# A change to a kernel

A Trainium2 kernel in raw Bass. Each change is traced through the code before it is run; then its result is given, and at the end why.

## The inputs

The reference program's inputs, by name, type and shape:

~~~text
x: float32 [6250, 512]
src: int32 [100000]
dst: int32 [100000]
L0_gnn_W: float32 [512, 512]
L0_gnn_b: float32 [512]
L0_mix_w_qkv: float32 [512, 1536]
L0_mix_w_out: float32 [512, 512]
L0_mix_b_out: float32 [512]
L0_ffn_router_w: float32 [512, 8]
L0_ffn_w1: float32 [8, 512, 256]
L0_ffn_b1: float32 [8, 256]
L0_ffn_w2: float32 [8, 256, 512]
L0_ffn_b2: float32 [8, 512]
L0_ffn_gamma: float32 [8, 512]
L0_ffn_beta: float32 [8, 512]
~~~

## The kernel

This version passes the check below. Parts that the changes do not touch are left out, as marked.

~~~python
from contextlib import ExitStack
import concourse.bass as bass
from concourse import mybir
FP32 = mybir.dt.float32
FP32R = mybir.dt.float32r
BF16 = mybir.dt.bfloat16
I32 = mybir.dt.int32
U32 = mybir.dt.uint32
ALU = mybir.AluOpType
ACT = mybir.ActivationFunctionType
P = 128
N = 6250
D = 512
E = 100000
C = D // P
HEAD = 64
HEADS = D // HEAD
NX = 8
# ... lines 19 to 23 left out
NT = 50
REAL = -(-N // P)
LAST = N - (REAL - 1) * P
WINDOWS = REAL
PAIR = 2 * P
BLOCKS = -(-E // PAIR)
BG = -(-BLOCKS // P)
STEPS = 8
TURNS = -(-(BLOCKS + WINDOWS - 1) // STEPS)
T = TURNS * STEPS
SLOTS = 2 * STEPS
SPLIT = (0, 1, 3, 4, 5, 7)
TILE_SPLIT = len(SPLIT) // 2
MB = 106
# ... lines 38 to 61 left out
        self.eng, self.sem, self.n = eng, sem, 0
# ... lines 63 to 65 left out
    def add(self, ins):
        ins.then_inc(self.sem, 1)
        self.n = self.n + 1
# ... lines 69 to 76 left out
def tile_of(x, t):
    return x[:, bass.ds(t, 1), :].rearrange("p a n -> p (a n)")
def flat(v):
    return v.rearrange("p a b -> p (a b)")
def build(nc, x, src, dst, gW, gb, wqkv, wout, bout, rw, w1, b1, w2, b2, gamma, beta, out):
    with ExitStack() as ctx:
        uid = [0]
        retired = []
        def stage(run, words, *args):
            own = []
            def sem(name):
                uid[0] += 1
                own.append(nc.alloc_semaphore(name=f"{name}_{uid[0]}"))
                return own[-1]
            uid[0] += 1
            with nc.sbuf_tensor(f"scratch_{uid[0]}", [P, words], FP32) as scratch:
                run(nc, sem, d, k, X, Mem(scratch, words), *args)
            for s in retired:
                nc.release_semaphore(s)
            retired[:] = own
            if run is not combine:
                for s in own:
                    nc.gpsimd.sem_clear(s)
        def dram(name, shape, dt=FP32):
            return nc.dram_tensor(name, shape, dt, kind="Internal").ap()
        d = dict(
# ... lines 103 to 107 left out
            xs=dram("xs_scratch", (MB * P, D)),
            ys=dram("ys_scratch", (MB * P, D)),
        )
        big = ctx.enter_context(nc.sbuf_tensor("big", [P, NT * D], FP32))
        X = big[:, :].rearrange("p (t n) -> p t n", n=D)
        KEPT, LATE = 3912, 1264
        keep = Mem(ctx.enter_context(nc.sbuf_tensor("kept", [P, KEPT], FP32)), KEPT)
        k = dict(
            ident=keep.take(P), tri=keep.take(P), ones=keep.take(P), bd=keep.take(P), iota=keep.take(P),
            pidx=keep.take(1), eps=keep.take(1), epsm=keep.take(1), epsz=keep.take(1),
            rowmask=keep.take(NT), stats=keep.take(NT, 6), rstd=keep.take(NT), nmr=keep.take(NT),
            sdeg=keep.take(NT), dinv=keep.take(NT), small=keep.take(8, NT),
# ... lines 120 to 126 stand in the diff
            M1=late.take(NT, NX), M2=late.take(NT, NX), v12=late.take(NT, 2),
            pos=late.take(2, NT, dt=I32), gate=late.take(2, NT),
            expert=late.take(MB, dt=I32), wr=late.take(C, NX),
# ... lines 130 to 134 left out
def prepare(nc, sem, d, k, X, keep, banks, x, src, dst, gW, bout):
    W = keep.take(C, D)
    boutb = keep.take(D)
    xn = [keep.take(D) for _ in range(2)]
    xT = [keep.take(C, P) for _ in range(2)]
    xb = [keep.take(D) for _ in range(2)]
    nat_i = keep.take(BG, PAIR, dt=I32)
    nat_s = keep.take(BG, PAIR)
    nat_d = keep.take(BG, PAIR)
    dT = keep.take(2, BG * P, dt=I32)
    dT2 = keep.take(2, BG * P, dt=I32)
# ... lines 146 to 154 stand in the diff
    onehot = keep.take(BG, T)
    spread = keep.take(2, P)
# ... lines 157 to 164 stand in the diff
    s_iota, s_const = sem("iotas_made"), sem("constants_made")
    s_natd, s_dTp = sem("dst_converted"), sem("dst_transposed")
    s_var, s_sq, s_ln = sem("variances"), sem("std_done"), sem("ln_ready")
    s_xn, s_T, s_xT, s_h, s_hs = sem("xn_made"), sem("xn_transposed"), sem("xT_copied"), sem("h_made"), sem("h_kept")
    s_xb = sem("xb_made")
    s_xTst = [sem(f"xT_stored{u}") for u in range(2)]
# ... lines 171 to 256 stand in the diff
            nc.vector.memset(nat_i, -1).then_inc(s_edges0, 1)
            nc.vector.memset(nat_s.bitcast(I32), 0).then_inc(s_edges0, 1)
            nc.vector.memset(X[:, REAL - 1:NT, :], 0.0).then_inc(s_xz, 1)
            nc.vector.memset(zero, 0.0).then_inc(s_z, 1)
# ... lines 261 to 267 left out
            link(nc.vector.memset(k["bd"][0:HEAD, 0:HEAD], 1.0))
            link(nc.vector.memset(k["bd"][HEAD:P, HEAD:P], 1.0))
            dve.wait_ge(s_iota, 2)
# ... lines 271 to 277 stand in the diff
            dve.sem_inc(s_const, 1)
            dve.wait_ge(s_dst, 48)
            nc.vector.tensor_copy(flat(nat_d), flat(nat_i)).then_inc(s_natd, 1)
            dve.wait_ge(s_dTp, 1)
            for half in range(2):
                link.add(nc.vector.tensor_copy(dT[:, half, :], banks[5 + half][:, :]))
            link.wait()
            link(nc.vector.tensor_single_scalar(flat(dT2), flat(dT), P.bit_length() - 1, ALU.arith_shift_right))
# ... lines 286 to 331 stand in the diff
            pe.sem_inc(s_h, 2)
            pe.sem_inc(s_hs, 2)
            for u in range(2):
                pe.sem_inc(s_xTst[u], 16)
                pe.sem_inc(s_xbst[u], 16)
            pe.wait_ge(s_const, 1)
            pe.wait_ge(s_natd, 1)
            for half in range(2):
                for g in range(BG):
                    last = nc.tensor.transpose(banks[5 + half][:, g * P:(g + 1) * P], nat_d[:, g, half * P:(half + 1) * P], k["ident"])
# ... lines 342 to 366 stand in the diff
        mix_in(nc, sem, d, k, X, keep, Mem(tensor, words, FP32R), banks, wqkv, wout, gb)
def mix_in(nc, sem, d, k, X, keep, rounded, banks, wqkv, wout, gb):
    A = keep.take(2 * C, D)
# ... lines 370 to 375 left out
    xT = keep.take(2, D)
# ... lines 377 to 379 left out
    zero = keep.take(P)
    keep.at = kvm
# ... lines 382 to 397 left out
    s_xT = [sem(f"xT_loaded{u}") for u in range(2)]
    s_K, s_kr, s_k, s_V, s_v, s_kv = (sem(n) for n in ("k_made", "k_read", "k_ready", "v_made", "v_ready", "kv_summed"))
    s_z, s_z1, s_rz = sem("zeros_ready"), sem("norm_read"), sem("norm_inverted")
    s_Z = sem("inverses_spread")
    s_bd, s_Mp, s_M = sem("kv_blocks_ready"), sem("m_made"), sem("m_kept")
    s_xp, s_xb = sem("xT_pair_loaded"), [sem(f"xb_loaded{u}") for u in range(2)]
# ... lines 404 to 410 left out
    with nc.Block() as block:
# ... lines 412 to 443 left out
        def _(pool):
            with pool.Fori(0, TURNS) as i:
                for slot in range(SLOTS):
                    if slot % STEPS == 0:
                        pool.wait_ge(s_idx, 2 * i + slot // STEPS + 1)
                    pool.wait_ge(s_agg, STEPS * i + slot // 2 + 1)
                    pool.sem_inc(s_pc, 1)
                    pool.indirect_dma_start(G[:, slot, :], None, d["h"],
                                            bass.IndirectOffsetOnAxis(ap=idx[:, slot:slot + 1], axis=0)).then_inc(s_g[slot], 16)
# ... lines 453 to 498 left out
                nc.vector.tensor_scalar(idx[:, half * STEPS:(half + 1) * STEPS], k["edge_src"][:, cols], 0.0, None, ALU.add).then_inc(s_idx, 1)
# ... lines 500 to 515 left out
            link(nc.vector.tensor_scalar(sel[:, C - 1, :], k["iota"][0:HEADS, :], float(HEAD), None, ALU.is_ge))
            for c in range(C):
                link(nc.vector.tensor_scalar(sel[:, c, :], sel[:, C - 1, :], 2.0 * c, k["pidx"][0:HEADS, :], ALU.add, ALU.is_equal))
# ... lines 519 to 536 left out
                            nc.vector.scalar_tensor_tensor(tile_of(X, t), gbb, k["sdeg"][:, bass.ds(t, 1)], tile_of(X, t), ALU.mult, ALU.add).then_inc(s_bg, 1)
# ... lines 538 to 584 left out
        def _(pe):
# ... lines 586 to 681 left out
                    for c in range(C):
                        last = nc.tensor.matmul(psO[u][:, :], eq[c // 2][:, c % 2, u * P:(u + 1) * P], M[:, c, :], start=c == 0, stop=c == C - 1)
                    last.then_inc(s_O, 1)
# ... lines 685 to 770 stand in the diff
    xm = [keep.take(D) for _ in range(V)]
    x2 = [keep.take(D) for _ in range(2)]
    xT = [keep.take(C, P) for _ in range(2)]
# ... lines 774 to 777 left out
    S = k["small"]
    psT, psL = banks[0:2], banks[2:4]
    s_w = sem("router_loaded")
    s_xm = [sem(f"xm_loaded{v}") for v in range(V)]
    s_g, s_x1, s_st, s_x1st = sem("gcn_ready"), sem("x1_made"), sem("stats_made"), sem("x1_stored")
    s_var, s_sq, s_ln = sem("variances"), sem("std_done"), sem("ln_ready")
    s_x2, s_T, s_xT, s_L, s_lg = (sem(n) for n in ("x2_made", "x2_transposed", "xT_copied", "logits_made", "logits_kept"))
    s_norm, s_gate, s_e = sem("x_normed"), sem("gate_gaps"), sem("gate_exps")
    s_c, s_ac, s_vc, s_vo = sem("vector_chain"), sem("act_ordered"), sem("choice_chain"), sem("vector_ordered")
    with nc.Block() as block:
        @block.sync
        def _(sp):
            for v in range(V):
                sp.dma_start(xm[v], d["xm"][v * P:(v + 1) * P, :]).then_inc(s_xm[v], 16)
            sp.dma_start(k["wr"], rw.rearrange("(c p) e -> p c e", p=P)).then_inc(s_w, 16)
            def store(t):
                sp.dma_start(d["x1"][bass.ds(t * P, P), :], tile_of(X, t)).then_inc(s_x1st, 16)
            with sp.Fori(0, NT // V - 1) as i:
                for v in range(V):
                    sp.wait_ge(s_x1, V * i + v + 1)
                    store(V * i + v)
                    sp.dma_start(xm[v], d["xm"][bass.ds((V * i + V + v) * P, P), :]).then_inc(s_xm[v], 16)
            for v in range(V):
                sp.wait_ge(s_x1, NT - V + v + 1)
                store(NT - V + v)
            sp.wait_ge(s_x1st, 16 * NT)
# ... lines 804 to 810 left out
                    nc.scalar.activation(g[v], tile_of(X, t), ACT.Relu, scale=k["dinv"][:, bass.ds(t, 1)]).then_inc(s_g, 1)
# ... lines 812 to 819 left out
                    nc.scalar.activation(x2[u], tile_of(X, t), ACT.Identity, bias=k["nmr"][:, bass.ds(t, 1)], scale=k["rstd"][:, bass.ds(t, 1)]).then_inc(s_x2, 1)
# ... lines 821 to 839 left out
                    nc.vector.bn_stats(k["stats"][:, bass.ds(t, 1), :].rearrange("p a s -> p (a s)"), tile_of(X, t)).then_inc(s_st, 1)
# ... lines 841 to 852 left out
                    nc.vector.tensor_scalar(tile_of(X, t), tile_of(X, t), k["rstd"][:, bass.ds(t, 1)], k["nmr"][:, bass.ds(t, 1)], ALU.mult, ALU.add).then_inc(s_norm, 1)
# ... lines 854 to 877 left out
                        then(nc.vector.tensor_scalar(M[:, bass.ds(t, 1), :].rearrange("p a e -> p (a e)"), k["iota"][:, 0:NX], ixf[u][:, m:m + 1],
                                                     k["rowmask"][:, bass.ds(t, 1)], ALU.is_equal, ALU.mult))
# ... lines 880 to 889 left out
        def _(pe):
            pe.sem_inc(s_T, 2)
            pe.sem_inc(s_L, 2)
            pe.sem_inc(s_lg, 2)
            pe.wait_ge(s_w, 16)
            with pe.Fori(0, NT // 2) as i:
                for u in range(2):
                    pe.wait_ge(s_x2, 2 * i + u + 1)
                    for c in range(C):
                        last = nc.tensor.transpose(psT[u][:, c * P:(c + 1) * P], x2[u][:, c * P:(c + 1) * P], k["ident"])
                    last.then_inc(s_T, 1)
                for u in range(2):
                    pe.wait_ge(s_xT, 2 * i + u + 1)
                    pe.wait_ge(s_lg, 2 * i + u + 1)
                    for c in range(C):
                        last = nc.tensor.matmul(psL[u][:, 0:NX], xT[u][:, c, :], k["wr"][:, c, :], start=c == 0, stop=c == C - 1)
                    last.then_inc(s_L, 1)
def dispatch(nc, sem, d, k, X, keep, banks):
# ... lines 908 to 911 left out
    slot = keep.take(2, NT)
    zeros = keep.take(NT)
    cnt, nb, binc, bexc, base = (keep.take(NX) for _ in range(5))
# ... lines 915 to 926 stand in the diff
            rank = banks[0][:, 0:NT * NX].rearrange("p (t e) -> p t e", e=NX)
            total = banks[1][:, 0:NT * NX].rearrange("p (t e) -> p t e", e=NX)
            for e in range(NX):
                link.add(nc.vector.tensor_tensor_scan(incl[:, :, e], total[:, :, e], zeros, 0.0, ALU.add, ALU.add))
            link.wait()
            link.add(nc.vector.tensor_tensor(pos, incl, rank, ALU.add))
            link(nc.vector.tensor_scalar(ni[:, 0, :], incl[:, NT - 1, :], float(P - 1), None, ALU.add))
            link.add(nc.vector.tensor_tensor(pos, pos, total, ALU.subtract))
# ... lines 935 to 940 stand in the diff
            for m, M in enumerate((k["M1"], k["M2"])):
                link(nc.vector.tensor_tensor(pick[:, m], M, pos, ALU.mult))
# ... lines 943 to 945 left out
            link(nc.vector.tensor_scalar(ex, k["iota"][:, 0:MB], bexc[:, 1:2], None, ALU.is_ge))
            for e in range(2, NX):
                link(nc.vector.scalar_tensor_tensor(ex, k["iota"][:, 0:MB], bexc[:, e:e + 1], ex, ALU.is_ge, ALU.add))
            link(nc.vector.tensor_copy(k["expert"], ex))
        @block.tensor
        def _(pe):
            pe.wait_ge(s_both, 1)
            nc.tensor.matmul(banks[0][:, 0:NT * NX], k["tri"], flat(both), start=True, stop=True)
            nc.tensor.matmul(banks[1][:, 0:NT * NX], k["ones"], flat(both), start=True, stop=True).then_inc(s_ps, 1)
# ... lines 955 to 960 stand in the diff
                    pool.indirect_dma_start(d["xs"], bass.IndirectOffsetOnAxis(ap=k["pos"][0:rows, m, t:t + 1], axis=0), X[0:rows, t, :], None).then_inc(s_out, 16)
            pool.wait_ge(s_out, 32 * REAL)
def experts(nc, sem, d, k, X, keep, banks, w1, b1, w2, b2, gamma, beta):
# ... lines 964 to 967 left out
    xs = [m.take(D) for _ in range(4)]
    xb = [m.take(D) for _ in range(4)]
    xsT, hb, hT, r, n, g, y = ([m.take(w) for _ in range(2)] for w in (D, F, F, D, D, D, D))
    st, mv, sd, rs, nm = ([m.take(w) for _ in range(2)] for w in (6, 2, 1, 1, 1))
    psX, psH, psG, psY = banks[0:2], banks[2:4], banks[4:6], banks[6:8]
# ... lines 973 to 975 left out
    s_T, s_xT, s_H, s_hb, s_G, s_hT, s_Y = (sem(n) for n in ("x_transposed", "xT_copied", "h_made", "h_biased", "h_transposed", "hT_copied", "y_made"))
    s_xb, s_r, s_v, s_sd, s_y, s_pc = (sem(n) for n in ("x_biased", "r_made", "var_made", "std_made", "y_ready", "pool_ordered"))
    s_st, s_rs, s_nm, s_n, s_g, s_vo = (sem(n) for n in ("stats_made", "rstd_made", "mean_scaled", "normed", "gamma_applied", "vector_ordered"))
    def pipeline(eng, turn, ahead, behind):
        lo, hi = 4 * -(-behind // 4), (MB - ahead) // 4 * 4
# ... lines 981 to 989 left out
    with nc.Block() as block:
        @block.sync
        def _(sp):
            sp.dma_start(flat(b1b), b1.rearrange("(o e) n -> o (e n)", o=1).broadcast_to([P, NX * F])).then_inc(s_bb, 16)
# ... lines 994 to 1089 left out
                        last = nc.tensor.transpose(psX[v][:, c * P:(c + 1) * P], xs[j][:, c * P:(c + 1) * P], k["ident"])
# ... lines 1091 to 1102 left out
                        last = nc.tensor.transpose(psG[v][:, c * P:(c + 1) * P], hb[v][:, c * P:(c + 1) * P], k["ident"])
# ... lines 1104 to 1149 left out
        def _(pool):
            for t in range(REAL):
                r = t % R
                if t >= R:
                    pool.wait_ge(s_o, t - R + 1)
                rows = P if t < REAL - 1 else LAST
                for j, (y, s) in enumerate(((y1, s_y1), (y2, s_y2))):
                    pool.indirect_dma_start(y[r][0:rows, :], None, d["ys"], bass.IndirectOffsetOnAxis(ap=k["pos"][0:rows, j, t:t + 1], axis=0)).then_inc(s[r], 16)
        @block.vector
        def _(dve):
            def tile(t, i, r, rows):
                dve.wait_ge(s_x1[r], 16 * i + 16)
                dve.wait_ge(s_y1[r], 16 * i + 16)
                nc.vector.scalar_tensor_tensor(o1[r][0:rows, :], y1[r][0:rows, :], k["gate"][0:rows, 0, bass.ds(t, 1)], x1[r][0:rows, :], ALU.mult, ALU.add).then_inc(s_o1, 1)
                dve.wait_ge(s_y2[r], 16 * i + 16)
                dve.wait_ge(s_o1, t + 1)
                dve.wait_ge(s_st[r], 16 * i + 16)
                nc.vector.scalar_tensor_tensor(o[r][0:rows, :], y2[r][0:rows, :], k["gate"][0:rows, 1, bass.ds(t, 1)], o1[r][0:rows, :], ALU.mult, ALU.add).then_inc(s_o, 1)
            for r in range(R):
                dve.sem_inc(s_st[r], 16)
            with dve.Fori(0, turns) as i:
                for r in range(R):
                    tile(R * i + r, i, r, P)
            tile(REAL - 1, turns, 0, LAST)
_INS = ["x", "src", "dst", "L0_gnn_W", "L0_gnn_b", "L0_mix_w_qkv", "L0_mix_w_out", "L0_mix_b_out", "L0_ffn_router_w",
        "L0_ffn_w1", "L0_ffn_b1", "L0_ffn_w2", "L0_ffn_b2", "L0_ffn_gamma", "L0_ffn_beta"]
def kernel(**inputs):
# ... lines 1177 to 1181 left out
    for name in _INS:
        a = np.ascontiguousarray(inputs[name])
        arrays[f"in_{name}"] = a
        args.append(nc.dram_tensor(f"in_{name}", a.shape, mybir.dt.from_np(a.dtype), kind="ExternalInput").ap())
    args.append(nc.dram_tensor("out_x", (N, D), FP32, kind="ExternalOutput").ap())
# ... lines 1187 to 1189 left out
~~~

## The check

Each version is built for the chip and then run in the instruction-level simulator with its race detector on. The run must end, and the outputs must be finite and agree with the reference within bounds. A version can fail by a data race, a semaphore race, a deadlock, NaN or inf, wrong values, a read of memory that it has not written, or a refusal by the build. The simulator fills memory that was never written with NaN and refuses most reads of bytes that still belong to an earlier tile.

## Change 1, to the kernel above

~~~diff
--- before.py
+++ after.py
@@ -120,7 +120,7 @@
             win=keep.take(T + STEPS, dt=I32), edge_src=keep.take(2 * (T + STEPS)), edge_dst=keep.take(2 * (T + STEPS)),
         )
         banks = [ctx.enter_context(nc.psum_tensor(f"bank{i}", [P, 512], FP32)) for i in range(8)]
-        stage(prepare, 22000, banks, x, src, dst, gW, bout)
+        stage(prepare, 23600, banks, x, src, dst, gW, bout)
         stage(mix, 11040, banks, wqkv, wout, gb)
         late = Mem(ctx.enter_context(nc.sbuf_tensor("late", [P, LATE], FP32)), LATE)
         k.update(
@@ -146,9 +146,9 @@
     lo = keep.take(2, BG * P, dt=BF16)
     hi = keep.take(2, BG * P, dt=BF16)
     HB = 16
-    onelo = [keep.take(HB, P, dt=BF16) for _ in range(2)]
-    onehi = [keep.take(HB, WINDOWS + 1, dt=BF16) for _ in range(2)]
-    iota_b = keep.take(P, dt=BF16)
+    onelo = [keep.take(P, HB, dt=BF16) for _ in range(2)]
+    onehi = [keep.take(WINDOWS + 1, HB, dt=BF16) for _ in range(2)]
+    iota_b = keep.take(P, HB, dt=BF16)
     iota_i = keep.take(T, dt=I32)
     iota_t = keep.take(T)
     zero = keep.take(D)
@@ -157,8 +157,15 @@
     block_of = keep.take(T)
     over_w = keep.take(T)
     S = k["small"]
-    LOADS = 6
-    per_load = (REAL - 1) // LOADS
+    L = keep.take(5, NT)
+    TURNS_X = NT // 2
+    GRAPH = -(-BLOCKS // HB) // 2
+    assert 2 * GRAPH + 1 >= -(-BLOCKS // HB) and 2 * GRAPH <= TURNS_X
+    STOPS = (0, 4, 8, GRAPH, 14, 16, 18, 20, TURNS_X - 1)
+    SCHEDULE = {14: 1, 16: 2, 18: 3, 20: 4}
+    X_LOADS = (0, 10, 18, 26, 34, 42, REAL - 1)
+    LOADS = len(X_LOADS) - 1
+    NORM = {4: 1, 8: 2, GRAPH: 3, 16: 4, 20: 5}
     s_x = [sem(f"x_loaded{i}") for i in range(LOADS + 1)]
     s_xz, s_edges0, s_w = sem("x_pad_zeroed"), sem("edges_padded"), sem("weights_loaded")
     s_src, s_dst = sem("src_loaded"), sem("dst_loaded")
@@ -171,86 +178,114 @@
     s_xbst = [sem(f"xb_stored{u}") for u in range(2)]
     s_lo, s_hist = sem("onehots_made"), sem("histogram_step")
     s_deg, s_sdeg, s_dinv = sem("degrees_done"), sem("sqrt_degree"), sem("dinv_made")
-    s_sc = [sem(f"h_scaled{u}") for u in range(2)]
-    s_hst, s_z, s_zst = sem("h_stored"), sem("zero_row"), sem("slots_zeroed")
+    s_sc, s_vo = sem("h_scaled"), sem("vector_ordered")
+    s_hst, s_z = sem("h_stored"), sem("zero_row")
     s_c, s_pe, s_sch = sem("vector_chain"), sem("schedule_products"), sem("schedule_tables")
     s_pc, s_ac = sem("pool_ordered"), sem("act_ordered")
     psT, psH, psD, psA, psB = banks[0:2], banks[2:4], banks[4], banks[5], banks[6]
-    x_rows = x
+    s_bout = sem("b_out_loaded")
     full = (BLOCKS - 1) // P * P
     rest = (E // PAIR) - full
     tail = E - (E // PAIR) * PAIR
+    def norm_tiles(n):
+        return slice(X_LOADS[n], X_LOADS[n + 1] if n < LOADS - 1 else NT)
+    def edges(eng, a, to, s):
+        g = full // P
+        eng.dma_start(to[:, 0:g, :], a[0:full * PAIR].rearrange("(g p j) -> p g j", p=P, j=PAIR)).then_inc(s, 16)
+        eng.dma_start(to[0:rest, g, :], a[full * PAIR:(full + rest) * PAIR].rearrange("(p j) -> p j", j=PAIR)).then_inc(s, 16)
+        eng.dma_start(to[rest:rest + 1, g, 0:tail], a[E - tail:E].rearrange("(p j) -> p j", p=1)).then_inc(s, 16)
+    def rows(eng, i):
+        a, b = X_LOADS[i], X_LOADS[i + 1]
+        eng.dma_start(X[:, a:b, :], x[a * P:b * P, :].rearrange("(t p) n -> p t n", p=P)).then_inc(s_x[i], 16)
     with nc.Block() as block:
         @block.sync
         def _(sp):
             sp.wait_ge(s_edges0, 2)
-            for a, to, s in ((dst, nat_i, s_dst), (src, nat_s.bitcast(I32), s_src)):
-                g = full // P
-                sp.dma_start(to[:, 0:g, :], a[0:full * PAIR].rearrange("(g p j) -> p g j", p=P, j=PAIR)).then_inc(s, 16)
-                sp.dma_start(to[0:rest, g, :], a[full * PAIR:(full + rest) * PAIR].rearrange("(p j) -> p j", j=PAIR)).then_inc(s, 16)
-                sp.dma_start(to[rest:rest + 1, g, 0:tail], a[E - tail:E].rearrange("(p j) -> p j", p=1)).then_inc(s, 16)
-            for i in range(LOADS):
-                a = i * per_load
-                sp.dma_start(X[:, a:a + per_load, :], x_rows[a * P:(a + per_load) * P, :].rearrange("(t p) n -> p t n", p=P)).then_inc(s_x[i], 16)
-            sp.wait_ge(s_xz, 1)
-            a = (REAL - 1) * P
-            sp.dma_start(X[0:96, REAL - 1, :], x_rows[a:a + 96, :]).then_inc(s_x[LOADS], 16)
-            sp.dma_start(X[96:LAST, REAL - 1, :], x_rows[a + 96:N, :]).then_inc(s_x[LOADS], 16)
+            edges(sp, dst, nat_i, s_dst)
+            rows(sp, 0)
             sp.dma_start(W, gW.rearrange("(c p) n -> p c n", p=P)).then_inc(s_w, 16)
-            sp.dma_start(boutb, bout.rearrange("(a n) -> a n", a=1).broadcast_to([P, D])).then_inc(s_w, 16)
-            sp.wait_ge(s_z, 1)
-            sp.dma_start(d["xs"].rearrange("(b p) n -> p b n", p=P), zero.unsqueeze(1).to_broadcast([P, MB, D])).then_inc(s_zst, 16)
-            with sp.Fori(0, NT // 2) as i:
+            sp.dma_start(boutb, bout.rearrange("(a n) -> a n", a=1).broadcast_to([P, D])).then_inc(s_bout, 16)
+            def stores(i):
                 for u in range(2):
                     sp.wait_ge(s_xb, 2 * i + u + 1)
                     sp.dma_start(d["xb"][bass.ds((2 * i + u) * P, P), :], xb[u]).then_inc(s_xbst[u], 16)
                     sp.wait_ge(s_xT, 2 * i + u + 1)
                     sp.dma_start(d["xnT"][bass.ds(2 * i + u, 1), :, :].rearrange("a p n -> p (a n)"), flat(xT[u])).then_inc(s_xTst[u], 16)
-            with sp.Fori(0, NT // 2) as i:
-                sp.wait_ge(s_sc[0], i + 1)
-                sp.wait_ge(s_sc[1], i + 1)
+            def store_h(i):
                 sp.dma_start(d["h"][bass.ds(i * 2 * P, 2 * P), :].rearrange("(t p) n -> p t n", p=P), X[:, bass.ds(2 * i, 2), :]).then_inc(s_hst, 16)
+            with sp.Fori(0, GRAPH + 1) as i:
+                stores(i)
+            with sp.Fori(GRAPH + 1, TURNS_X) as i:
+                stores(i)
+                sp.wait_ge(s_hs, 2 * i + 2)
+                store_h(i - 1)
+                sp.wait_ge(s_sc, 2 * i - 2 * GRAPH)
+                store_h(i - GRAPH - 1)
+            sp.wait_ge(s_hs, NT + 2)
+            store_h(TURNS_X - 1)
             for u in range(2):
-                sp.wait_ge(s_xTst[u], 16 * (NT // 2) + 16)
-                sp.wait_ge(s_xbst[u], 16 * (NT // 2) + 16)
-            sp.wait_ge(s_hst, 16 * (NT // 2))
-            sp.wait_ge(s_zst, 16)
+                sp.wait_ge(s_xTst[u], 16 * TURNS_X + 16)
+                sp.wait_ge(s_xbst[u], 16 * TURNS_X + 16)
+            sp.wait_ge(s_hst, 16 * TURNS_X)
         @block.gpsimd
         def _(pool):
             nc.gpsimd.iota(iota_i, [[1, T]], base=0, channel_multiplier=0).then_inc(s_iota, 1)
             nc.gpsimd.iota(dT[:, 0, 0:1], [[1, 1]], base=0, channel_multiplier=1).then_inc(s_iota, 1)
-            pool.wait_ge(s_w, 32)
-            pool.wait_ge(s_x[LOADS], 32)
-            for i in range(LOADS):
-                pool.wait_ge(s_x[i], 16)
-            pool.wait_ge(s_const, 1)
-            with pool.Fori(0, NT // 2) as i:
+            pool.wait_ge(s_bout, 16)
+            def biased(i):
                 for u in range(2):
                     pool.wait_ge(s_xbst[u], 16 * i + 16)
                     pool.sem_inc(s_pc, 1)
                     nc.gpsimd.tensor_tensor(xb[u], tile_of(X, 2 * i + u), boutb, ALU.add).then_inc(s_xb, 1)
+            for n in range(LOADS):
+                pool.wait_ge(s_x[n], 16)
+                with pool.Fori(X_LOADS[n] // 2, X_LOADS[n + 1] // 2) as i:
+                    biased(i)
+            pool.wait_ge(s_x[LOADS], 32)
+            biased(TURNS_X - 1)
         @block.scalar
         def _(act):
-            act.wait_ge(s_var, 1)
-            nc.scalar.activation(S[:, 0, :], S[:, 1, :], ACT.Sqrt, bias=k["eps"]).then_inc(s_sq, 1)
-            act.wait_ge(s_ln, 1)
-            with act.Fori(0, NT // 2) as i:
+            def std(n):
+                act.wait_ge(s_var, n + 1)
+                t = norm_tiles(n)
+                nc.scalar.activation(L[:, 0, t], L[:, 1, t], ACT.Sqrt, bias=k["eps"]).then_inc(s_sq, 1)
+                act.wait_ge(s_ln, n + 1)
+            def pair(i):
                 for u in range(2):
                     act.wait_ge(s_T, 2 * i + u + 1)
                     act.sem_inc(s_ac, 1)
                     nc.scalar.activation(xn[u], tile_of(X, 2 * i + u), ACT.Identity,
                                          bias=k["nmr"][:, bass.ds(2 * i + u, 1)], scale=k["rstd"][:, bass.ds(2 * i + u, 1)]).then_inc(s_xn, 1)
+                for u in range(2):
                     act.wait_ge(s_T, 2 * i + u + 3)
                     act.wait_ge(s_h, 2 * i + u + 1)
                     act.wait_ge(s_xTst[u], 16 * i + 16)
                     nc.scalar.copy(flat(xT[u]), psT[u][:, :]).then_inc(s_xT, 1)
-            act.wait_ge(s_deg, 1)
-            nc.scalar.activation(k["sdeg"], S[:, 2, :], ACT.Sqrt).then_inc(s_sdeg, 1)
-            act.wait_ge(s_dinv, 1)
-            act.wait_ge(s_hs, NT + 2)
-            with act.Fori(0, NT // 2) as i:
-                t = tile_of(X, 2 * i + 1)
-                nc.scalar.activation(t, t, ACT.Identity, scale=k["dinv"][:, bass.ds(2 * i + 1, 1)]).then_inc(s_sc[1], 1)
+            act.wait_ge(s_x[0], 16)
+            for i in range(1, LOADS):
+                rows(act, i)
+            act.wait_ge(s_xz, 1)
+            a = (REAL - 1) * P
+            act.dma_start(X[0:96, REAL - 1, :], x[a:a + 96, :]).then_inc(s_x[LOADS], 16)
+            act.dma_start(X[96:LAST, REAL - 1, :], x[a + 96:N, :]).then_inc(s_x[LOADS], 16)
+            act.wait_ge(s_edges0, 2)
+            edges(act, src, nat_s.bitcast(I32), s_src)
+            std(0)
+            pair(0)
+            for a, b in zip(STOPS[:-1], STOPS[1:]):
+                if a in NORM:
+                    std(NORM[a])
+                if a == GRAPH:
+                    act.wait_ge(s_deg, 1)
+                    nc.scalar.activation(k["sdeg"], S[:, 2, :], ACT.Sqrt).then_inc(s_sdeg, 1)
+                    act.wait_ge(s_dinv, 1)
+                    act.wait_ge(s_hs, 2 * GRAPH + 2)
+                with act.Fori(a, b) as i:
+                    pair(i + 1)
+                    if a >= GRAPH:
+                        for u in range(2):
+                            t = tile_of(X, 2 * i + u - 2 * GRAPH)
+                            nc.scalar.activation(t, t, ACT.Identity, scale=k["dinv"][:, bass.ds(2 * i + u - 2 * GRAPH, 1)]).then_inc(s_sc, 1)
         @block.vector
         def _(dve):
             link = Chain(dve, s_c)
@@ -271,7 +306,7 @@
             nc.vector.tensor_copy(k["iota"], iota_i[:, 0:P])
             nc.vector.tensor_copy(iota_t, iota_i)
             link(nc.vector.tensor_copy(k["pidx"], dT[:, 0, 0:1]))
-            nc.vector.tensor_copy(iota_b, k["iota"])
+            nc.vector.tensor_copy(iota_b, k["iota"].unsqueeze(2).to_broadcast([P, P, HB]))
             nc.vector.tensor_scalar(k["ident"], k["iota"], k["pidx"], None, ALU.is_equal)
             nc.vector.tensor_scalar(k["tri"], k["iota"], k["pidx"], None, ALU.is_gt)
             link(nc.vector.tensor_scalar(k["rowmask"][:, REAL - 1:REAL], k["pidx"], float(LAST), None, ALU.is_lt))
@@ -286,46 +321,62 @@
             link(nc.vector.tensor_copy(flat(hi), flat(dT2)))
             link(nc.vector.tensor_single_scalar(flat(dT2), flat(dT), P - 1, ALU.bitwise_and))
             link(nc.vector.tensor_copy(flat(lo), flat(dT2)))
-            for i in range(LOADS + 1):
-                dve.wait_ge(s_x[i], 16 if i < LOADS else 32)
-                for t in range(i * per_load, min((i + 1) * per_load, NT)):
-                    last = nc.vector.bn_stats(k["stats"][:, t, :], X[:, t, :])
+            def norm(n):
+                t = norm_tiles(n)
+                ln_stats(nc, link, k, L, t)
+                dve.sem_inc(s_var, 1)
+                dve.wait_ge(s_sq, n + 1)
+                ln_scales(nc, link, k, L, t)
+                dve.sem_inc(s_ln, 1)
+            def onehots(n, r, u):
+                dve.wait_ge(s_hist, n + 1)
+                nc.vector.tensor_tensor(onelo[u], lo[:, u, bass.ds(r * HB, HB)].unsqueeze(1).to_broadcast([P, P, HB]), iota_b, ALU.is_equal)
+                nc.vector.tensor_tensor(onehi[u], hi[:, u, bass.ds(r * HB, HB)].unsqueeze(1).to_broadcast([P, WINDOWS + 1, HB]),
+                                        iota_b[:, 0:WINDOWS + 1, :], ALU.is_equal).then_inc(s_lo, 1)
+            def keep_h(t, u, scaled):
+                dve.wait_ge(s_h, t + 3)
+                dve.wait_ge(s_xb, t + 1)
+                nc.vector.tensor_scalar(tile_of(X, t), psH[u][:, :], k["dinv"][:, bass.ds(t, 1)] if scaled else 1.0, None, ALU.mult).then_inc(s_hs, 1)
+            dve.wait_ge(s_x[0], 16)
+            for t in range(X_LOADS[1]):
+                last = nc.vector.bn_stats(k["stats"][:, t, :], X[:, t, :])
             link(last)
-            ln_stats(nc, link, k, S)
-            dve.sem_inc(s_var, 1)
-            dve.wait_ge(s_sq, 1)
-            ln_scales(nc, link, k, S)
-            dve.sem_inc(s_ln, 1)
-            with dve.Fori(0, NT // 2) as i:
-                for u in range(2):
-                    dve.wait_ge(s_hist, 2 * i + u + 1)
-                    nc.vector.tensor_tensor(
-                        onelo[u],
-                        lo[:, u, bass.ds(i * HB, HB)].unsqueeze(2).to_broadcast([P, HB, P]),
-                        iota_b.unsqueeze(1).to_broadcast([P, HB, P]),
-                        ALU.is_equal)
-                    nc.vector.tensor_tensor(
-                        onehi[u],
-                        hi[:, u, bass.ds(i * HB, HB)].unsqueeze(2).to_broadcast([P, HB, WINDOWS + 1]),
-                        iota_b[:, 0:WINDOWS + 1].unsqueeze(1).to_broadcast([P, HB, WINDOWS + 1]),
-                        ALU.is_equal).then_inc(s_lo, 1)
-                for u in range(2):
-                    dve.wait_ge(s_h, 2 * i + u + 3)
-                    dve.wait_ge(s_xb, 2 * i + u + 1)
-                    nc.vector.tensor_scalar(tile_of(X, 2 * i + u), psH[u][:, :], 1.0, None, ALU.mult).then_inc(s_hs, 1)
-            dve.wait_ge(s_hist, 3 + NT)
-            nc.vector.memset(S[:, 2, :], 1.0)
-            link(nc.vector.tensor_copy(S[:, 3, :], psD[:, 0:NT]))
-            link(nc.vector.tensor_scalar(S[:, 2, 0:WINDOWS], S[:, 3, 0:WINDOWS], 1.0, 1e-12, ALU.add, ALU.max))
-            dve.sem_inc(s_deg, 1)
-            dve.wait_ge(s_sdeg, 1)
-            link(nc.vector.reciprocal(k["dinv"], k["sdeg"]))
-            dve.sem_inc(s_dinv, 1)
-            dve.wait_ge(s_hs, NT + 2)
-            with dve.Fori(0, NT // 2) as i:
-                t = tile_of(X, 2 * i)
-                nc.vector.tensor_scalar(t, t, k["dinv"][:, bass.ds(2 * i, 1)], None, ALU.mult).then_inc(s_sc[0], 1)
-            schedule_vector(nc, dve, link, k, S, nat_s, nat_d, nat_i, iota_t, onehot, over_w, spread, block_of, banks, s_src, s_pe, s_sch)
+            norm(0)
+            for half in range(2):
+                onehots(half, 0, half)
+            for a, b in zip(STOPS[:-1], STOPS[1:]):
+                if a in NORM:
+                    dve.wait_ge(s_vo, 2 * a)
+                    norm(NORM[a])
+                if a == GRAPH:
+                    nc.vector.memset(S[:, 2, :], 1.0)
+                    dve.wait_ge(s_hist, 3 + 4 * GRAPH + 2)
+                    link(nc.vector.tensor_copy(S[:, 3, :], psD[:, 0:NT]))
+                    link(nc.vector.tensor_scalar(S[:, 2, 0:WINDOWS], S[:, 3, 0:WINDOWS], 1.0, 1e-12, ALU.add, ALU.max))
+                    dve.sem_inc(s_deg, 1)
+                    dve.wait_ge(s_sdeg, 1)
+                    link(nc.vector.reciprocal(k["dinv"], k["sdeg"]))
+                    dve.sem_inc(s_dinv, 1)
+                    schedule_vector(0, nc, dve, link, k, S, nat_s, nat_d, nat_i, iota_t, onehot, over_w, spread, block_of, banks, s_src, s_pe, s_sch)
+                if a in SCHEDULE:
+                    schedule_vector(SCHEDULE[a], nc, dve, link, k, S, nat_s, nat_d, nat_i, iota_t, onehot, over_w, spread, block_of, banks, s_src, s_pe, s_sch)
+                if 2 * a + X_LOADS[1] in X_LOADS[:-1]:
+                    n = X_LOADS.index(2 * a + X_LOADS[1])
+                    dve.wait_ge(s_x[n], 16)
+                    if n == LOADS - 1:
+                        dve.wait_ge(s_x[LOADS], 32)
+                with dve.Fori(a, b) as i:
+                    for u in range(2):
+                        if a < GRAPH:
+                            for half in range(2):
+                                onehots(4 * i + 2 * u + 2 + half, 2 * i + u + 1, half)
+                        keep_h(2 * i + u, u, a >= GRAPH)
+                    if a < 20:
+                        for u in range(2):
+                            nc.vector.bn_stats(k["stats"][:, bass.ds(2 * i + X_LOADS[1] + u, 1), :].rearrange("p a s -> p (a s)"), tile_of(X, 2 * i + X_LOADS[1] + u)).then_inc(s_vo, 1)
+            for u in range(2):
+                keep_h(NT - 2 + u, u, True)
+            schedule_vector(5, nc, dve, link, k, S, nat_s, nat_d, nat_i, iota_t, onehot, over_w, spread, block_of, banks, s_src, s_pe, s_sch)
         @block.tensor
         def _(pe):
             pe.sem_inc(s_T, 2)
@@ -342,25 +393,42 @@
             last.then_inc(s_dTp, 1)
             pe.wait_ge(s_z, 1)
             nc.tensor.matmul(psD[:, 0:WINDOWS + 1], zero[:, 0:P], zero[:, 0:WINDOWS + 1], start=True, stop=False).then_inc(s_hist, 2)
-            pe.wait_ge(s_w, 32)
-            with pe.Fori(0, NT // 2) as i:
-                for u in range(2):
-                    pe.wait_ge(s_xn, 2 * i + u + 1)
-                    for c in range(C):
-                        last = nc.tensor.transpose(psT[u][:, c * P:(c + 1) * P], xn[u][:, c * P:(c + 1) * P], k["ident"])
-                    last.then_inc(s_T, 1)
-                for u in range(2):
-                    pe.wait_ge(s_lo, 2 * i + u + 1)
-                    for j in range(HB):
-                        last = nc.tensor.matmul(psD[:, 0:WINDOWS + 1], onelo[u][:, j, :], onehi[u][:, j, :], start=False, stop=False)
-                    last.then_inc(s_hist, 1)
-                    pe.wait_ge(s_xT, 2 * i + u + 1)
-                    pe.wait_ge(s_hs, 2 * i + u + 1)
-                    for c in range(C):
-                        last = nc.tensor.matmul(psH[u][:, :], xT[u][:, c, :], W[:, c, :], start=c == 0, stop=c == C - 1)
-                    last.then_inc(s_h, 1)
-            nc.tensor.matmul(psD[:, 0:WINDOWS + 1], zero[:, 0:P], zero[:, 0:WINDOWS + 1], start=False, stop=True).then_inc(s_hist, 1)
-            schedule_tensor(nc, pe, k, S, nat_i, nat_d, onehot, over_w, spread, banks, s_pe, s_sch)
+            pe.wait_ge(s_w, 16)
+            def transpose(t, u):
+                pe.wait_ge(s_xn, t + 1)
+                for c in range(C):
+                    last = nc.tensor.transpose(psT[u][:, c * P:(c + 1) * P], xn[u][:, c * P:(c + 1) * P], k["ident"])
+                last.then_inc(s_T, 1)
+            def count(n, u):
+                pe.wait_ge(s_lo, n + 1)
+                for j in range(HB):
+                    last = nc.tensor.matmul(psD[:, 0:WINDOWS + 1], onelo[u][:, :, j], onehi[u][:, :, j], start=False, stop=False)
+                last.then_inc(s_hist, 1)
+            def product(t, u):
+                pe.wait_ge(s_xT, t + 1)
+                pe.wait_ge(s_hs, t + 1)
+                for c in range(C):
+                    last = nc.tensor.matmul(psH[u][:, :], xT[u][:, c, :], W[:, c, :], start=c == 0, stop=c == C - 1)
+                last.then_inc(s_h, 1)
+            for u in range(2):
+                transpose(u, u)
+            for a, b in zip(STOPS[:-1], STOPS[1:]):
+                if a == GRAPH:
+                    for u in range(2):
+                        count(4 * GRAPH + u, u)
+                    nc.tensor.matmul(psD[:, 0:WINDOWS + 1], zero[:, 0:P], zero[:, 0:WINDOWS + 1], start=False, stop=True).then_inc(s_hist, 1)
+                if a in SCHEDULE:
+                    schedule_tensor(SCHEDULE[a], nc, pe, k, S, nat_i, nat_d, onehot, over_w, spread, banks, s_pe, s_sch)
+                with pe.Fori(a, b) as i:
+                    for u in range(2):
+                        if a < GRAPH:
+                            for half in range(2):
+                                count(4 * i + 2 * u + half, half)
+                        product(2 * i + u, u)
+                        transpose(2 * i + 2 + u, u)
+            for u in range(2):
+                product(NT - 2 + u, u)
+            schedule_tensor(5, nc, pe, k, S, nat_i, nat_d, onehot, over_w, spread, banks, s_pe, s_sch)
 def mix(nc, sem, d, k, X, keep, banks, wqkv, wout, gb):
     words = SLOTS * D + SLOTS * P + 4 * D
     with nc.sbuf_tensor("rounded", [P, words], FP32R) as tensor:
@@ -685,86 +753,97 @@
             with pe.Fori(2 * KV, TURNS) as i:
                 for s in range(STEPS):
                     step(i, s)
-def ln_stats(nc, link, k, S):
+def ln_stats(nc, link, k, S, t=slice(0, NT)):
     st = k["stats"].rearrange("p t c -> p c t")
-    link.add(nc.vector.tensor_tensor(S[:, 2, :], st[:, 1, :], st[:, 4, :], ALU.add))
-    link.add(nc.vector.tensor_tensor(S[:, 3, :], st[:, 1, :], st[:, 4, :], ALU.subtract))
-    link(nc.vector.tensor_tensor(S[:, 4, :], st[:, 2, :], st[:, 5, :], ALU.add))
-    link.add(nc.vector.tensor_scalar(S[:, 2, :], S[:, 2, :], 0.5, None, ALU.mult))
-    link(nc.vector.scalar_tensor_tensor(S[:, 3, :], S[:, 3, :], 0.25, S[:, 3, :], ALU.mult, ALU.mult))
-    link(nc.vector.scalar_tensor_tensor(S[:, 1, :], S[:, 4, :], 1.0 / D, S[:, 3, :], ALU.mult, ALU.add))
-def ln_scales(nc, link, k, S):
-    link(nc.vector.reciprocal(k["rstd"], S[:, 0, :]))
-    link(nc.vector.scalar_tensor_tensor(k["nmr"], S[:, 2, :], -1.0, k["rstd"], ALU.mult, ALU.mult))
-def schedule_vector(nc, dve, link, k, S, nat_s, nat_d, nat_i, iota_t, onehot, over_w, spread, block_of, banks, s_src, s_pe, s_sch):
+    link.add(nc.vector.tensor_tensor(S[:, 2, t], st[:, 1, t], st[:, 4, t], ALU.add))
+    link.add(nc.vector.tensor_tensor(S[:, 3, t], st[:, 1, t], st[:, 4, t], ALU.subtract))
+    link(nc.vector.tensor_tensor(S[:, 4, t], st[:, 2, t], st[:, 5, t], ALU.add))
+    link.add(nc.vector.tensor_scalar(S[:, 2, t], S[:, 2, t], 0.5, None, ALU.mult))
+    link(nc.vector.scalar_tensor_tensor(S[:, 3, t], S[:, 3, t], 0.25, S[:, 3, t], ALU.mult, ALU.mult))
+    link(nc.vector.scalar_tensor_tensor(S[:, 1, t], S[:, 4, t], 1.0 / D, S[:, 3, t], ALU.mult, ALU.add))
+def ln_scales(nc, link, k, S, t=slice(0, NT)):
+    link(nc.vector.reciprocal(k["rstd"][:, t], S[:, 0, t]))
+    link(nc.vector.scalar_tensor_tensor(k["nmr"][:, t], S[:, 2, t], -1.0, k["rstd"][:, t], ALU.mult, ALU.mult))
+def schedule_vector(part, nc, dve, link, k, S, nat_s, nat_d, nat_i, iota_t, onehot, over_w, spread, block_of, banks, s_src, s_pe, s_sch):
     W = WINDOWS + 1
     col = [S[0:W, 4, i:i + 1] for i in range(12)]
     cnt, start, end, first, last_, nb, t0, t1, bm, some = col[:10]
     ints = S[0:W, 5, 0:4].bitcast(I32)
     ps = banks[5]
-    dve.wait_ge(s_src, 48)
-    nc.vector.memset(k["edge_src"], 0.0)
-    nc.vector.memset(k["edge_dst"], -1.0)
-    nc.vector.memset(k["win"], 0)
-    nc.vector.tensor_copy(nat_i.bitcast(FP32), nat_s.bitcast(I32)).then_inc(s_sch, 1)
-    dve.wait_ge(s_pe, 1)
-    link(nc.vector.tensor_copy(cnt, ps[0:W, 0:1]))
-    dve.sem_inc(s_sch, 1)
-    dve.wait_ge(s_pe, 2)
-    link(nc.vector.tensor_copy(start, ps[0:W, 1:2]))
-    link(nc.vector.tensor_tensor(end, start, cnt, ALU.add))
-    link.add(nc.vector.tensor_copy(ints[:, 0:1], start))
-    link(nc.vector.tensor_scalar(ints[:, 1:2], end, -1.0, None, ALU.add))
-    link(nc.vector.tensor_single_scalar(ints[:, 2:4], ints[:, 0:2], PAIR.bit_length() - 1, ALU.arith_shift_right))
-    link.add(nc.vector.tensor_copy(first, ints[:, 2:3]))
-    link.add(nc.vector.tensor_copy(last_, ints[:, 3:4]))
-    link(nc.vector.tensor_scalar(some, cnt, 0.0, None, ALU.is_gt))
-    link(nc.vector.tensor_scalar(nb, last_, first, 1.0, ALU.subtract, ALU.add))
-    link(nc.vector.tensor_tensor(nb, nb, some, ALU.mult))
-    dve.sem_inc(s_sch, 1)
-    dve.wait_ge(s_pe, 3)
-    link(nc.vector.tensor_copy(t0, ps[0:W, 2:3]))
-    link.add(nc.vector.tensor_tensor(t1, t0, nb, ALU.add))
-    link(nc.vector.tensor_tensor(bm, first, t0, ALU.subtract))
-    link.add(nc.vector.tensor_scalar(over_w[0:W, :], iota_t[0:W, :], t0, None, ALU.is_ge))
-    link.add(nc.vector.tensor_scalar(spread[0:W, 0, :], k["ones"][0:W, :], bm, None, ALU.mult))
-    link(nc.vector.tensor_scalar(spread[0:W, 1, :], k["ones"][0:W, :], k["pidx"][0:W, :], None, ALU.mult))
-    link(nc.vector.scalar_tensor_tensor(over_w[0:W, :], iota_t[0:W, :], t1, over_w[0:W, :], ALU.is_lt, ALU.mult))
-    dve.sem_inc(s_sch, 1)
-    dve.wait_ge(s_pe, 4)
-    link.add(nc.vector.tensor_tensor(block_of, ps[:, 0:T], iota_t, ALU.add))
-    link.add(nc.vector.tensor_copy(k["win"][:, 0:T], banks[6][:, 0:T]))
-    link(nc.vector.tensor_scalar(over_w, banks[6][:, 0:T], float(P), None, ALU.mult))
-    for g in range(BG):
-        last = nc.vector.tensor_scalar(onehot[:, g, :], block_of, float(-P * g), k["pidx"], ALU.add, ALU.is_equal)
-    last.then_inc(s_sch, 1)
-    for half in range(2):
-        to = k["edge_src"].rearrange("p (t h) -> p h t", h=2)[:, half, 0:T]
-        dve.wait_ge(s_pe, 5 + half)
-        nc.vector.tensor_copy(to, banks[5 + half][:, 0:T])
-    for half in range(2):
-        to = k["edge_dst"].rearrange("p (t h) -> p h t", h=2)[:, half, 0:T]
-        dve.wait_ge(s_pe, 7 + half)
-        nc.vector.tensor_tensor(to, banks[2 + half][:, 0:T], over_w, ALU.subtract)
-def schedule_tensor(nc, pe, k, S, nat_i, nat_d, onehot, over_w, spread, banks, s_pe, s_sch):
+    if part == 0:
+        dve.wait_ge(s_src, 48)
+        nc.vector.memset(k["edge_src"], 0.0)
+        nc.vector.memset(k["edge_dst"], -1.0)
+        nc.vector.memset(k["win"], 0)
+        nc.vector.tensor_copy(nat_i.bitcast(FP32), nat_s.bitcast(I32)).then_inc(s_sch, 1)
+    if part == 1:
+        dve.wait_ge(s_pe, 1)
+        link(nc.vector.tensor_copy(cnt, ps[0:W, 0:1]))
+        dve.sem_inc(s_sch, 1)
+    if part == 2:
+        dve.wait_ge(s_pe, 2)
+        link(nc.vector.tensor_copy(start, ps[0:W, 1:2]))
+        link(nc.vector.tensor_tensor(end, start, cnt, ALU.add))
+        link.add(nc.vector.tensor_copy(ints[:, 0:1], start))
+        link(nc.vector.tensor_scalar(ints[:, 1:2], end, -1.0, None, ALU.add))
+        link(nc.vector.tensor_single_scalar(ints[:, 2:4], ints[:, 0:2], PAIR.bit_length() - 1, ALU.arith_shift_right))
+        link.add(nc.vector.tensor_copy(first, ints[:, 2:3]))
+        link.add(nc.vector.tensor_copy(last_, ints[:, 3:4]))
+        link(nc.vector.tensor_scalar(some, cnt, 0.0, None, ALU.is_gt))
+        link(nc.vector.tensor_scalar(nb, last_, first, 1.0, ALU.subtract, ALU.add))
+        link(nc.vector.tensor_tensor(nb, nb, some, ALU.mult))
+        dve.sem_inc(s_sch, 1)
+    if part == 3:
+        dve.wait_ge(s_pe, 3)
+        link(nc.vector.tensor_copy(t0, ps[0:W, 2:3]))
+        link.add(nc.vector.tensor_tensor(t1, t0, nb, ALU.add))
+        link(nc.vector.tensor_tensor(bm, first, t0, ALU.subtract))
+        link.add(nc.vector.tensor_scalar(over_w[0:W, :], iota_t[0:W, :], t0, None, ALU.is_ge))
+        link.add(nc.vector.tensor_scalar(spread[0:W, 0, :], k["ones"][0:W, :], bm, None, ALU.mult))
+        link(nc.vector.tensor_scalar(spread[0:W, 1, :], k["ones"][0:W, :], k["pidx"][0:W, :], None, ALU.mult))
+        link(nc.vector.scalar_tensor_tensor(over_w[0:W, :], iota_t[0:W, :], t1, over_w[0:W, :], ALU.is_lt, ALU.mult))
+        dve.sem_inc(s_sch, 1)
+    if part == 4:
+        dve.wait_ge(s_pe, 4)
+        link.add(nc.vector.tensor_tensor(block_of, ps[:, 0:T], iota_t, ALU.add))
+        link.add(nc.vector.tensor_copy(k["win"][:, 0:T], banks[6][:, 0:T]))
+        link(nc.vector.tensor_scalar(over_w, banks[6][:, 0:T], float(P), None, ALU.mult))
+        for g in range(BG):
+            last = nc.vector.tensor_scalar(onehot[:, g, :], block_of, float(-P * g), k["pidx"], ALU.add, ALU.is_equal)
+        last.then_inc(s_sch, 1)
+    if part == 5:
+        for half in range(2):
+            to = k["edge_src"].rearrange("p (t h) -> p h t", h=2)[:, half, 0:T]
+            dve.wait_ge(s_pe, 5 + half)
+            nc.vector.tensor_copy(to, banks[5 + half][:, 0:T])
+        for half in range(2):
+            to = k["edge_dst"].rearrange("p (t h) -> p h t", h=2)[:, half, 0:T]
+            dve.wait_ge(s_pe, 7 + half)
+            nc.vector.tensor_tensor(to, banks[(7, 4)[half]][:, 0:T], over_w, ALU.subtract)
+def schedule_tensor(part, nc, pe, k, S, nat_i, nat_d, onehot, over_w, spread, banks, s_pe, s_sch):
     W = WINDOWS + 1
     nat_f = nat_i.bitcast(FP32)
     ps = banks[5]
-    pe.wait_ge(s_sch, 1)
-    nc.tensor.matmul(ps[0:W, 0:1], S[:, 3, 0:W], k["ones"][:, 0:1], start=True, stop=True).then_inc(s_pe, 1)
-    pe.wait_ge(s_sch, 2)
-    nc.tensor.matmul(ps[0:W, 1:2], k["tri"][0:W, 0:W], S[0:W, 4, 0:1], start=True, stop=True).then_inc(s_pe, 1)
-    pe.wait_ge(s_sch, 3)
-    nc.tensor.matmul(ps[0:W, 2:3], k["tri"][0:W, 0:W], S[0:W, 4, 5:6], start=True, stop=True).then_inc(s_pe, 1)
-    pe.wait_ge(s_sch, 4)
-    nc.tensor.matmul(ps[:, 0:T], spread[0:W, 0, :], over_w[0:W, :], start=True, stop=True)
-    nc.tensor.matmul(banks[6][:, 0:T], spread[0:W, 1, :], over_w[0:W, :], start=True, stop=True).then_inc(s_pe, 1)
-    pe.wait_ge(s_sch, 5)
-    for table, first in ((nat_f, 5), (nat_d, 2)):
-        for half in range(2):
-            for g in range(BG):
-                last = nc.tensor.matmul(banks[first + half][:, 0:T], table[:, g, half * P:(half + 1) * P], onehot[:, g, :], start=g == 0, stop=g == BG - 1)
-            last.then_inc(s_pe, 1)
+    if part == 1:
+        pe.wait_ge(s_sch, 1)
+        nc.tensor.matmul(ps[0:W, 0:1], S[:, 3, 0:W], k["ones"][:, 0:1], start=True, stop=True).then_inc(s_pe, 1)
+    if part == 2:
+        pe.wait_ge(s_sch, 2)
+        nc.tensor.matmul(ps[0:W, 1:2], k["tri"][0:W, 0:W], S[0:W, 4, 0:1], start=True, stop=True).then_inc(s_pe, 1)
+    if part == 3:
+        pe.wait_ge(s_sch, 3)
+        nc.tensor.matmul(ps[0:W, 2:3], k["tri"][0:W, 0:W], S[0:W, 4, 5:6], start=True, stop=True).then_inc(s_pe, 1)
+    if part == 4:
+        pe.wait_ge(s_sch, 4)
+        nc.tensor.matmul(ps[:, 0:T], spread[0:W, 0, :], over_w[0:W, :], start=True, stop=True)
+        nc.tensor.matmul(banks[6][:, 0:T], spread[0:W, 1, :], over_w[0:W, :], start=True, stop=True).then_inc(s_pe, 1)
+    if part == 5:
+        pe.wait_ge(s_sch, 5)
+        for table, first in ((nat_f, (5, 6)), (nat_d, (7, 4))):
+            for half in range(2):
+                for g in range(BG):
+                    last = nc.tensor.matmul(banks[first[half]][:, 0:T], table[:, g, half * P:(half + 1) * P], onehot[:, g, :], start=g == 0, stop=g == BG - 1)
+                last.then_inc(s_pe, 1)
 def route(nc, sem, d, k, X, keep, banks, rw):
     V = 5
     g = [keep.take(D) for _ in range(V)]
@@ -915,12 +994,27 @@
     ni = keep.take(2, NX, dt=I32)
     iota_i = keep.take(P, dt=I32)
     ex = keep.take(MB)
+    zero = keep.take(D)
+    ends = keep.take(NX)
+    ends_i = keep.take(NX, dt=I32)
+    full = 2 * N // P
     s_c, s_both, s_ps, s_pos, s_out = sem("vector_chain"), sem("choices_ready"), sem("ranks_made"), sem("slots_ready"), sem("rows_sent")
+    s_ends, s_zst = sem("last_blocks_known"), sem("spare_slots_zeroed")
     with nc.Block() as block:
+        @block.sync
+        def _(sp):
+            sp.wait_ge(s_ends, 1)
+            sp.dma_start(d["xs"][full * P:MB * P, :].rearrange("(b p) n -> p b n", p=P), zero.unsqueeze(1).to_broadcast([P, MB - full, D])).then_inc(s_zst, 16)
+            sp.wait_ge(s_zst, 16)
+            sp.wait_ge(s_ends, 2)
+            for e in range(NX):
+                b = sp.value_load(ends_i[0:1, e:e + 1], min_val=0, max_val=MB - 1)
+                sp.dma_start(d["xs"][bass.ds(b * P, P), :], zero).then_inc(s_zst, 16)
         @block.vector
         def _(dve):
             link = Chain(dve, s_c)
             nc.vector.memset(zeros, 0.0)
+            nc.vector.memset(zero, 0.0).then_inc(s_ends, 1)
             link(nc.vector.tensor_tensor(flat(both), flat(k["M1"]), flat(k["M2"]), ALU.add))
             dve.sem_inc(s_both, 1)
             dve.wait_ge(s_ps, 1)
@@ -935,6 +1029,9 @@
             link(nc.vector.tensor_single_scalar(ni[:, 1, :], ni[:, 0, :], P.bit_length() - 1, ALU.arith_shift_right))
             link(nc.vector.tensor_copy(nb, ni[:, 1, :]))
             link(nc.vector.tensor_tensor_scan(binc, nb, zeros[:, 0:NX], 0.0, ALU.add, ALU.add))
+            link(nc.vector.tensor_scalar(ends, binc, -1.0, 0.0, ALU.add, ALU.max))
+            link(nc.vector.tensor_copy(ends_i, ends))
+            dve.sem_inc(s_ends, 1)
             link(nc.vector.tensor_tensor(bexc, binc, nb, ALU.subtract))
             link(nc.vector.tensor_scalar(base, bexc, float(P), None, ALU.mult))
             link(nc.vector.tensor_tensor(pos, pos, base.unsqueeze(1).to_broadcast([P, NT, NX]), ALU.add))
@@ -955,6 +1052,7 @@
         @block.gpsimd
         def _(pool):
             pool.wait_ge(s_pos, 1)
+            pool.wait_ge(s_zst, 16 * (NX + 1))
             for t in range(REAL):
                 rows = P if t < REAL - 1 else LAST
                 for m in range(2):
~~~

### Trace

1. The diff, hunk by hunk.
 - `stage(prepare, 23600, ...)`: scratch grows.
 - Takes: `onelo`, `onehi`, `iota_b` become edge-minor; new `L`, `STOPS`, `SCHEDULE`, `X_LOADS`, `NORM`.
 - Semaphores: `s_sc` becomes one semaphore; `s_vo`, `s_bout` are new; `s_zst` leaves prepare.
 - Sync, gpsimd and scalar: loads move partly to the ACT queue, h stores are split, and normalisation goes piecewise.
 - Vector and tensor: two histogram rounds per half turn, scaling folded in, schedule in six parts, with banks 7 and 4 for `nat_d`.
 - `ln_stats`, `ln_scales`: slice argument.
 - Dispatch: `zero`, `ends`, `ends_i`, a sync program that zeroes part of `xs`, and a gpsimd wait.

2. Constants. BLOCKS = 391, BG = 4, T = 440, REAL = 49, LAST = 106. `GRAPH = -(-BLOCKS // HB) // 2` is 25 // 2 = 12, and the assert reads 25 >= 25 and 24 <= 25. STOPS = 0,4,8,12,14,16,18,20,24.

3. Does prepare fit? In words: W 2048, boutb 512, xn/xT/xb 3072, nat and dT tables 5120, lo/hi 1024, onelo 2048, onehi 800, iota_b 1024, iotas 880, zero 512, onehot 1760, spread 256, block_of/over_w 880, L 250. That is 20186, below 23600 if bf16 takes half a word each. The live total is 102400 + 15648 + 94400 = 212448 bytes. The Trainium skill's SBUF page gives 224 KiB less 16 KiB scratch, about 208 KiB. It fits by about 400 bytes; `late` is allocated after `mix`.

4. Are statistics present before each norm? The prologue does tiles 0..9. Loop a=0 does `2 * i + X_LOADS[1] + u` = 10..17, a=4 does 18..25, a=8 does 26..33, a=12 and 14 do 34..41, a=16 and 18 do 42..49. `dve.wait_ge(s_vo, 2 * a)` at 4, 8, 12, 16, 20 asks 8, 16, 24, 32, 40, exactly what was issued. Loads are awaited at a=0,4,8,12,16 (10, 18, 26, 34, 42), the last also asking `s_x[LOADS]` 32. ACT runs `pair(i + 1)`: at a=4 it starts tile 10, at a=12 tile 26, at a=20 tile 42, each after the matching `std`. Every scale exists before use.

5. Histogram. `onehots` runs n = 0,1, then 4i+2u+2+half to 49, with r = 0..24; `count` runs 0..47 in the loops, then 48, 49. `s_hist` starts at 2, so buffer n waits for count n-2. Final value is 2+50+1 = 53, and `3 + 4 * GRAPH + 2` = 53. The operands `onelo[u][:, :, j]` step 16 elements along the free dimension, partitions coming from dim 0. Values -1..127 are exact in bf16.

6. Could PE, ACT and DVE wait in a circle? At turn i=3 PE does count 12,13, product 6, transpose 8, count 14,15, product 7, transpose 9. DVE does onehots 14,15 (needs counts 12,13), keep_h(6), onehots 16,17, keep_h(7). Transpose 8 needs xn(8), which needs `s_T` 9, meaning transpose 6: done in turn 2. Copy of xT(8) needs transpose 8 and product 6. Transpose 9 over psT[1] follows xn(9), which ACT issues behind copy 7 in its strict FIFO. No cycle.

7. At GRAPH, ACT waits `s_ln` 4, then `s_deg`. DVE does norm(3), then waits 53 on `s_hist`. PE needs `s_lo` 50, already issued at i=11, and its transposes 24,25 come from pair(12). ACT's `s_hs` 26 means keep_h(0..23). Those tiles are kept unscaled and scaled by ACT as 2i+u-24 for i=12..23; tiles 24..49 take `dinv` in `keep_h`. Each tile is scaled once.

8. Sync. At i=13, `s_hs` 28 covers tile 25 and store_h(12) sends 24,25; `s_sc` 2 covers tiles 0,1, sent by store_h(0). At i=24, `s_sc` 24 and store_h(11). The last is store_h(24) after `s_hs` 52. Twenty-five stores, 400. ACT supplies `s_sc` 2i-24 in turn i-1, after pair(i), whose copies need stores(i-1), already issued. This chain advances.

9. X hazards. `keep_h` waits for product t (hence xn read) and `s_xb` t+1 (gpsimd read); bn_stats of that tile was earlier on DVE, and DVE waited for it before that tile's norm (`link(last)` for tiles 0..9, `s_vo` for the later ones). The tail DMA waits `s_xz`, and gpsimd's last pair waits `s_x[LOADS]` 32, covering tile 49's memset too. gpsimd ranges 0-5, 5-9, 9-13, 13-17, 17-21, 21-24 plus turn 24 cover all 25 turns.

10. Schedule parts. `s_sch` 1 is raised at a=12, PE part 1 runs at 14; `s_sch` 2 at 14 and PE at 16; 3 at 16 and PE at 18; 4 at 18 and PE at 20; 5 at 20 and the end. DVE part p waits on `s_pe` p at the same stop, before its loop, and PE reaches that stop from earlier turns only. Does normalisation overwrite `S[:, 3]` or `S[:, 4]`? norm works in `L`, so no. Bank 4 was read under `s_hist` 53 before `s_sch` 5, and bank 7 has no printed earlier use here; banks 5 and 6 are read before the onehot increment. Order holds.

11. `nat_s` is filled on the ACT queue after `s_edges0` 2; part 0 waits `s_src` 48. `s_w` is now one DMA, awaited at 16; boutb has `s_bout`.

12. Dispatch. full = 97; the bulk DMA zeroes blocks 97..105 after `s_ends` 1, which only the memset can meet. 12500 rows fill at least 98 blocks, so blocks below 97 are always used and only each expert's last can be partial, which is `binc - 1`. `ends_i` is linked before `dve.sem_inc(s_ends, 1)`, and sync waits 2 before `value_load`. The value is at most 105. `s_zst` totals 16 + 128 = 144 = `16 * (NX + 1)`, awaited by gpsimd before any scatter. The bulk is finished before expert DMAs. Two of those overlap only if an expert is empty; with 12500 choices over 8 experts nothing printed points to that, though the input is not shown.

13. Dispatch needs 528 more words; its `stage` size is in a left-out line, so that cannot be settled. `route` uses the default slice, unchanged in effect.

14. Forecast. No printed count disagrees. The riskiest new access is the scatter into `xs` over freshly zeroed blocks, closed by `pool.wait_ge(s_zst, 16 * (NX + 1))`. Remaining risks are the unseen dispatch size, the narrow SBUF margin and an empty expert. A pass is expected.

Verdict before the run: it passes the check (chance of passing: 77 in 100).

### Result

The version passed the check.

## Why change 1 passed

A near version produced NaN or inf:

~~~text
NonfiniteError: xs_scratch has 13312 nan elements, 20.3125%
~~~

From that version to this one (the hunks that bear on the fault; 6 others are left out):

~~~diff
--- before.py
+++ after.py
@@ -998,10 +995,25 @@
     iota_i = keep.take(P, dt=I32)
     ex = keep.take(MB)
+    zero = keep.take(D)
+    ends = keep.take(NX)
+    ends_i = keep.take(NX, dt=I32)
+    full = 2 * N // P
     s_c, s_both, s_ps, s_pos, s_out = sem("vector_chain"), sem("choices_ready"), sem("ranks_made"), sem("slots_ready"), sem("rows_sent")
+    s_ends, s_zst = sem("last_blocks_known"), sem("spare_slots_zeroed")
     with nc.Block() as block:
+        @block.sync
+        def _(sp):
+            sp.wait_ge(s_ends, 1)
+            sp.dma_start(d["xs"][full * P:MB * P, :].rearrange("(b p) n -> p b n", p=P), zero.unsqueeze(1).to_broadcast([P, MB - full, D])).then_inc(s_zst, 16)
+            sp.wait_ge(s_zst, 16)
+            sp.wait_ge(s_ends, 2)
+            for e in range(NX):
+                b = sp.value_load(ends_i[0:1, e:e + 1], min_val=0, max_val=MB - 1)
+                sp.dma_start(d["xs"][bass.ds(b * P, P), :], zero).then_inc(s_zst, 16)
         @block.vector
         def _(dve):
             link = Chain(dve, s_c)
             nc.vector.memset(zeros, 0.0)
+            nc.vector.memset(zero, 0.0).then_inc(s_ends, 1)
             link(nc.vector.tensor_tensor(flat(both), flat(k["M1"]), flat(k["M2"]), ALU.add))
             dve.sem_inc(s_both, 1)
@@ -1018,4 +1030,7 @@
             link(nc.vector.tensor_copy(nb, ni[:, 1, :]))
             link(nc.vector.tensor_tensor_scan(binc, nb, zeros[:, 0:NX], 0.0, ALU.add, ALU.add))
+            link(nc.vector.tensor_scalar(ends, binc, -1.0, 0.0, ALU.add, ALU.max))
+            link(nc.vector.tensor_copy(ends_i, ends))
+            dve.sem_inc(s_ends, 1)
             link(nc.vector.tensor_tensor(bexc, binc, nb, ALU.subtract))
             link(nc.vector.tensor_scalar(base, bexc, float(P), None, ALU.mult))
@@ -1038,4 +1053,5 @@
         def _(pool):
             pool.wait_ge(s_pos, 1)
+            pool.wait_ge(s_zst, 16 * (NX + 1))
             for t in range(REAL):
                 rows = P if t < REAL - 1 else LAST
~~~

The easiest place to break was `xs_scratch`. The change removes the DMA in prepare that zeroed all of `d["xs"]`, while dispatch scatters only 12500 rows (2 x 6250) into blocks of 128 rows. Each expert's last block can therefore keep rows that nobody writes.

Two writes in dispatch replace the lost zeroing. The bulk DMA covers blocks from `full` = 97 to 105. One DMA per expert covers block `binc - 1`, through `ends_i` and `value_load`. At least 98 blocks are in use, so a block below 97 is either full or some expert's last block. `pool.wait_ge(s_zst, 16 * (NX + 1))` asks for 144, all nine DMAs, so every zero lands before the first scatter.

The near version lacks the zeroing in dispatch. Its prepare is not printed, but the NaN shows that no write there covered these rows. Its message gives 13312 NaN elements at 20.3125%, so the access covered 65536 elements, which is one block of 128 x 512. 13312 is 26 rows of 512: likely the unfilled tail of one expert's last block. The message does not name the block or the instruction.

The deciding rule is the check's: memory that was never written holds NaN. The differing lines that prevent it are the sync program in dispatch, `ends` and `ends_i`, the two increments of `s_ends`, and the gpsimd wait.

On a chip. No chip run of this version is shown, and a pass in the simulator leaves that open.

The trace in hindsight. Step 12 decided it: it recounts `full` as 97, the partial block as `binc - 1`, and `s_zst` as 16 + 128 = 144, and step 14 names the right line. 

Step 3 assumed that bf16 takes half a word; its 20186 words and 212448 bytes recount. Step 13 rested on a left-out line, the dispatch scratch size. The pass settles that both stages build.

The doubt about an empty expert is settled only for the tested input: no race was reported. With an empty expert two zeroing DMAs could name the same block, both writing zeros; whether the tested input has one is not shown.

To carry over. When a change drops a whole-buffer zeroing that sparse scatters relied on, list every row that the scatters leave unwritten, and check that the replacement writes cover those rows and have all completed before the first scatter.
